# A change to a kernel

A Trainium2 kernel in raw Bass. Each change is traced through the code before it is run; then its result is given, and at the end why.

## The inputs

From the reference program:

~~~python
kernel_name = 'mk_seq_preln_d1_jaxref_r4_b1bb38'
~~~

The reference program's inputs, by name, type and shape:

~~~text
L0_attn_q_x: float32 [4, 2048, 256]
L0_attn_ln1_w: float32 [256]
L0_attn_ln1_b: float32 [256]
L0_attn_wq: float32 [256, 256]
L0_attn_bq: float32 [256]
L0_attn_wk: float32 [256, 256]
L0_attn_bk: float32 [256]
L0_attn_wv: float32 [256, 256]
L0_attn_bv: float32 [256]
L0_attn_wo: float32 [256, 256]
L0_attn_bo: float32 [256]
L0_attn_ln2_w: float32 [256]
L0_attn_ln2_b: float32 [256]
L0_attn_fc_w: float32 [256, 1024]
L0_attn_fc_b: float32 [1024]
L0_attn_proj_w: float32 [1024, 256]
L0_attn_proj_b: float32 [256]
L0_ffn_gate_w: float32 [8, 256]
L0_ffn_gate_b: float32 [8]
L0_ffn_expert_w: float32 [8, 256, 256]
L0_ffn_expert_b: float32 [8, 256]
~~~

## The kernel

This version passes the check below. Parts that the changes do not touch are left out, as marked.

~~~python
import numpy as np
from contextlib import ExitStack
import concourse.bass as bass
from concourse import mybir
BATCH, SEQ, D = 4, 2048, 256
H, HD = 16, 16
MLP = 4 * D
E = 8
TOP = 2
P = 128
NC = D // P
NM = MLP // P
T = 512
SUB = T // P
TILES = BATCH * SEQ // T
PER_BATCH = SEQ // T
RING = 4
XRING = 4
X2RING = 2
SLOTS = 4
NQ = 4
QT = T // NQ
TB = 4
TA = 2 * TB
GG = QT // TA
RG = 4
ROUNDS = GG // RG
K_PARTS, Q_PARTS = (0, 0, 1), (0, 1, 0)
KP = HD * len(K_PARTS)
TERMS = tuple(zip(K_PARTS, Q_PARTS))
EPS = 1e-5
DEN_EPS = 1e-6
LAG = {"L": 0, "DS": 0, "D1": 0, "X": 0, "D2": 0, "QK": 1, "VL": 1, "VT": 1, "B0": 1, "B9": 1, "Y": 2, "N": 2, "A2": 2, "R": 2,
       "H": 2, "J7": 3, "JA": 3, "XS": 4, "J2": 4, "Z": 4, "E": 4, "F1": 7, "F3": 7, "FX": 7, "XL": 7, "F2": 7}
FULL = ["L", "XS", "M1", "J2", "Y", "M2", "DS", "M3", "Z", "D1", "M4", "VL", "XL", "QK", "X", "E", "J7", "F1", "N", "D2", "A2", "F3",
        "FX", "R", "VT", "F2", "B0", "H", "B9", "JA"]
HEAD = ["L", "XS", "M1", "J2", "Y", "M2", "DS", "M3", "Z", "D1", "M4", "VL", "XL", "QK", "E", "X", "J7", "G", "N", "D2", "F1", "A2",
        "F3", "FX", "R", "VT", "F2", "B0", "H", "B9", "JA"]
def of_round(r):
    return "BC" if r[0] == "M" else r[0], int(r[1]) - 1
def rounds(name):
    out = {}
    for r in range(ROUNDS):
        c, b = {
            "pq_full0": (1, 0), "pq_free0": (1, 0), "pq_full1": (1, 0), "pq_free1": (1, 0), "rest_ready": (2, 0),
            "pt_free0": (0, r % 2 == 0), "pt_free1": (0, r % 2 == 1), "am_used": (0, 1),
            "ps_full0": (0, 2 * (r < ROUNDS - 1)), "ps_free0": (0, 2 * (r < ROUNDS - 1)),
            "ps_full1": (0, 2 * (r < ROUNDS - 1)), "ps_free1": (0, 2 * (r < ROUNDS - 1)),
            "nd_out": (0, 16 * (r == ROUNDS - 1)), "num_in": (0, 48 * (r == ROUNDS - 1)),
        }[name]
        out.update({f"B{r + 1}": int(b), f"C{r + 1}": c, f"M{r + 1}": int(b) + c})
    return out
INC = {
    "pt_full0": {"P": 1, "X": 1, "D2": 1, "VT": 1, "H": 1, "F2": 1, "G": 1},
    "pt_free0": {"P": 1, "X": 1, "D2": 1, "VT": 1, "H": 1, "F2": 1, "G": 1, **rounds("pt_free0")},
    "pt_full1": {"X": 1, "D2": 1, "VT": 1, "H": 1, "F2": 1},
    "pt_free1": {"X": 1, "D2": 1, "VT": 1, "H": 1, "F2": 1, **rounds("pt_free1")},
    "pq_full0": {"D2": 1, "F1": 1, "F3": 1, **rounds("pq_full0")},
    "pq_free0": {"D2": 1, "F1": 1, "F3": 1, **rounds("pq_free0")},
    "pq_full1": {"D2": 1, "F1": 1, "F3": 1, **rounds("pq_full1")},
    "pq_free1": {"D2": 1, "F1": 1, "F3": 1, **rounds("pq_free1")},
    "am_used": rounds("am_used"),
    "ps_full0": {"B0": 1, "B9": 1, "D2": 1, "A2": 1, "E": 1, "VT": 1, **rounds("ps_full0")},
    "ps_free0": {"B0": 1, "B9": 1, "D2": 1, "A2": 1, "E": 1, "VT": 1, **rounds("ps_free0")},
    "ps_full1": {"B0": 1, "B9": 1, "D2": 1, "A2": 1, "E": 1, "VT": 1, **rounds("ps_full1")},
    "ps_free1": {"B0": 1, "B9": 1, "D2": 1, "A2": 1, "E": 1, "VT": 1, **rounds("ps_free1")},
    "pj_full0": {"J7": 1}, "pj_free0": {"JA": 1}, "pj_full1": {"J7": 1}, "pj_free1": {"JA": 1},
    "x_in": {"L": 16},
    "x2_out": {"XS": 16}, "x2_in": {"XL": 16},
    "var_ready": {"DS": 1, "A2": 1}, "rstd_ready": {"DS": 1, "A2": 1},
    "varz_ready": {"J2": 1}, "rstdz_ready": {"J2": 1},
    "xhat_ready": {"D1": 1},
    "f_ready": {"D2": 2 * NC}, "hi_ready": {"D2": 2 * NC}, "lo_ready": {"D2": 2 * NC},
    "q_out": {"D2": 64}, "k_out": {"D2": 64}, "v_out": {"D2": 16},
    "q_in": {"QK": 64}, "k_in": {"QK": 64}, "v_in": {"VL": 16 * NQ},
    "nd_out": rounds("nd_out"), "num_in": rounds("num_in"),
    "attnT_ready": {"N": 1},
# ... lines 78 to 89 left out
class Place:
    def __init__(self, stage, i, base, rates):
        self.stage, self.i, self.base, self.rates = stage, i, base, rates
        self.t = i - LAG[stage] if stage in LAG else None
    def at(self, name, more=0):
        value = self.base.get(name, 0) + more
        for index, rate in self.rates:
            if rate.get(name, 0):
                value = index * rate[name] + value
        return value
def total(stages):
    out = {}
    for name, by in INC.items():
        out[name] = sum(by.get(s, 0) for s in stages)
    return out
def plus(a, b, times=1):
    return {k: a.get(k, 0) + times * b.get(k, 0) for k in INC}
def walk(eng, run):
    base = total(["P"])
    def stages(names, i, rates):
        nonlocal base
        for s in names:
            run(Place(s, i, base, rates))
            base = plus(base, total([s]))
    def loop(lo, hi, names):
        nonlocal base
        rate = total(names)
        at = base
        with eng.Fori(0, hi - lo) as k:
            stages(names, k + lo, [(k, rate)])
        base = plus(at, rate, hi - lo)
    first = ["L", "DS", "D1", "X", "D2"]
    second = ["QK", "VL", "VT", "B0", "B9"]
    late = ["XS", "J2", "Z", "E"]
    last = ["XL", "F1", "F3", "FX", "F2"]
    def without(names, *out):
        return [s for s in names if s not in out]
    stages(["L", "DS", "D1", "X", "D2"], 0, [])
    stages(["L", "DS", "D1", "VL", "QK", "X", "D2", "WS", "VT", "B0", "B9"], 1, [])
    stages([s.replace("M", "B") for s in without(FULL, "J7", "JA", *late, *last)], 2, [])
    stages(without(FULL, *late, *last), 3, [])
    loop(4, 7, without(FULL, *last))
    at, rate, head = base, total(FULL), total(HEAD)
    epoch = plus(head, rate, PER_BATCH - 1)
    with eng.Fori(0, 2) as e:
        stages(HEAD, e * PER_BATCH + 7, [(e, epoch)])
        with eng.Fori(0, PER_BATCH - 1) as k:
            stages(FULL, e * PER_BATCH + k + 8, [(e, epoch), (k, rate)])
# ... lines 138 to 144 left out
def build(nc, x, wqkv, wo, fcw, pjw, gw, ew, eb, cols, rows, ident_d, mask_d, out):
    f32 = mybir.dt.float32
    f32r = mybir.dt.float32r
    ALU = mybir.AluOpType
    ACT = mybir.ActivationFunctionType
    AX = mybir.AxisListType.X
    ctx = ExitStack()
    with ctx:
        def sb(name, shape, dt=f32):
            return ctx.enter_context(nc.sbuf_tensor(name, shape, dt))
        def sem(name):
            return ctx.enter_context(nc.semaphore(name))
        w_qkv = sb("w_qkv", [P, 3, NC, D])
# ... lines 158 to 163 left out
        NCOL = 4 * NC + 3 * NC + NM
        col = sb("col", [P, NCOL])
        ln1w, ln1b, ln2w, ln2b = (col[:, NC * n:NC * (n + 1)] for n in range(4))
        b_qkv = col[:, 8:8 + 3 * NC]
        b_fc = col[:, 8 + 3 * NC:8 + 3 * NC + NM]
        row = sb("row", [P, 2 * D + 2 * E])
        ident = sb("ident", [P, P])
        mask = sb("mask", [P, P])
        mhalf = sb("mhalf", [P, 2 * SUB])
        x_sb = sb("x_sb", [P, XRING, SUB, D])
# ... lines 174 to 176 left out
        w_fc32 = zT[:, 2:4].rearrange("p r c t -> p (r c t)").rearrange("p (c m) -> p c m", c=NC)
# ... lines 178 to 204 left out
        vb = sb("vb", [P, NQ * GG, 2 * HD])
# ... lines 206 to 209 left out
        vd = ot
# ... lines 211 to 223 left out
        choice_i = ctx.enter_context(nc.sbuf_tensor("choice_i", [P, 4], mybir.dt.int32))
        pt = [ctx.enter_context(nc.psum_tensor(f"pt{n}", [P, 512], f32)) for n in range(2)]
        pq = [ctx.enter_context(nc.psum_tensor(f"pq{n}", [P, 512], f32)) for n in range(2)]
        ps = [ctx.enter_context(nc.psum_tensor(f"ps{n}", [P, 512], f32)) for n in range(2)]
        pj = [ctx.enter_context(nc.psum_tensor(f"pj{n}", [P, 512], f32)) for n in range(2)]
        qk_dram = [nc.dram_tensor(f"scratch_{n}", (len(TERMS), 2, 2, D, QT), f32, kind="Internal").ap() for n in "qk"]
        x2_dram = nc.dram_tensor("scratch_x2", (TILES, P, SUB, D), f32, kind="Internal").ap()
        v_dram = nc.dram_tensor("scratch_v", (D, T), f32, kind="Internal").ap()
        nd_dram = nc.dram_tensor("scratch_nd", (NQ, 2 * HD, H, QT), f32, kind="Internal").ap()
        S = {name: sem(name) for name in INC}
        w_in = [sem(f"w_in{n}") for n in range(9)]
        fold_done = sem("fold_done")
        const_done = sem("const_done")
        split_done = sem("split_done")
        x_t = x.rearrange("(n s p) d -> n p s d", s=SUB, p=P)
        out_t = out.rearrange("(n s p) d -> n p s d", s=SUB, p=P)
        block = ctx.enter_context(nc.Block())
        held = sem("held")
        def waiter(eng, own=False):
            def wait(name, value):
                if not isinstance(value, int) or value > 0:
                    eng.wait_ge(S[name], value)
                    if own and not isinstance(value, int):
                        eng.sem_inc(held, 1)
            return wait
        def qk_bank(j):
            return (ps[j], f"ps_full{j}") if j < NC else (pt[j - NC], f"pt_full{j - NC}")
        def vt_bank(u):
            return (pt[u], f"pt_full{u}") if u < 2 else (ps[u - 2], f"ps_full{u - 2}")
        def more_chosen(eng):
            return eng.value_load(choice_i[0:1, TOP:TOP + 1], min_val=0, max_val=1)
        @block.sync
        def _(sp):
            wait = waiter(sp, own=True)
            for n, (dst, src) in enumerate([
                (ident[:, :], ident_d), (col[:, :], cols), (w_qkv[:, :, :, :], wqkv), (row[:, :], rows),
                (mask[:, :], mask_d), (w_fc32, fcw), (w_o32, wo), (w_pj32, pjw),
                (w_g[:, :, :], gw),
            ]):
                sp.dma_start(dst, src).then_inc(w_in[n], 16)
            def run(p):
                at = p.at
                if p.stage == "L":
                    for u in range(2):
                        wait(f"pj_free{u}", at(f"pj_free{u}"))
                    sp.dma_start(x_sb[:, p.t % XRING], x_t[p.t]).then_inc(S["x_in"], 16)
                if p.stage == "XS":
                    for u in range(2):
                        wait(f"pj_free{u}", at(f"pj_free{u}"))
                    sp.dma_start(x2_dram[p.t], x2_sb[:, p.t % X2RING]).then_inc(S["x2_out"], 16)
                if p.stage == "XL":
                    wait("x2_out", at("x2_out"))
                    wait("out_stored", at("out_stored"))
                    sp.dma_start(out_sb[:, :, :], x2_dram[p.t]).then_inc(S["x2_in"], 16)
                if p.stage == "D2":
                    for n, c in enumerate("qk"):
                        wait(f"{c}_in", at(f"{c}_in"))
                        for m in range(NC):
# ... lines 282 to 284 left out
                            for (lo, hi), src in ((both, part), (again, part[:, 0:NQ])):
                                dst = qk_dram[n][lo:hi].rearrange("w f q (c p) t -> c p (w f q) t", p=P)[m]
                                sp.dma_start(dst, src).then_inc(S[f"{c}_out"], 16)
                if p.stage == "VL":
                    wait("v_out", at("v_out"))
                    wait("nd_out", at("nd_out"))
                    if isinstance(p.t, int) and p.t == 0:
                        sp.wait_ge(const_done, 4)
                    for j in range(NQ):
                        src = v_dram.rearrange("(h d) (j t) -> j d h t", d=HD, j=NQ)
                        sp.dma_start(vd[32 * j:32 * j + HD], src[j]).then_inc(S["v_in"], 16)
                if p.stage == "QK":
                    for b in range(2):
                        wait(f"ps_full{b}", at(f"ps_full{b}"))
                    for n, c, dst in ((0, "q", qd), (1, "k", kd)):
                        wait(f"{c}_out", at(f"{c}_out"))
                        for f in range(2):
                            for q in range(2):
                                sp.dma_start(dst[64 * f:64 * f + KP, q].bitcast(f32),
                                             qk_dram[n][:, f, q].rearrange("w (d h) t -> w d (h t)", h=H)
                                             ).then_inc(S[f"{c}_in"], 16)
                if p.stage in ("B4", "M4"):
                    wait("pt_free0", at("pt_free0"))
                    wait("pt_free1", at("pt_free1", 1))
                    sp.dma_start(nd_dram.rearrange("j e h t -> (j e) (h t)"), ot[:, :, :].rearrange("p h t -> p (h t)")
                                 ).then_inc(S["nd_out"], 16)
                    wait("attnT_ready", at("attnT_ready"))
                    wait("nd_out", at("nd_out", 16))
                    for c, dst in ((0, num[:, 0]), (1, num[:, 1]), (2, den)):
                        src = nd_dram[:, P // H * c:P // H * (c + 1)].rearrange("j e h t -> (e h) j t")
                        sp.dma_start(dst.rearrange("p (j t) -> p j t", j=NQ), src).then_inc(S["num_in"], 16)
                if p.stage == "FX":
                    wait("choice_ready", at("choice_ready"))
                    more = more_chosen(sp)
                    with sp.If(more > 0):
                        with sp.Fori(0, E) as e:
                            sp.wait_ge(S["x_sum"], at("x_sum", 2 * e))
                            sp.sem_inc(held, 1)
                            sp.dma_start(w_x, ew[:, e]).then_inc(S["xw_in"], 16)
                            sp.dma_start(b_e[:, TOP], eb[:, e]).then_inc(S["xw_in"], 16)
                    with sp.Else():
                        sp.sem_inc(S["xw_in"], 32 * E)
                if p.stage == "F2":
                    for u in range(2):
                        wait(f"pt_free{u}", at(f"pt_free{u}", 1))
                    sp.dma_start(out_t[p.t], out_sb[:, :, :]).then_inc(S["out_stored"], 16)
            walk(sp, run)
            sp.wait_ge(S["out_stored"], 16 * (TILES + 1))
        @block.gpsimd
        def _(pool):
            wait = waiter(pool)
            nc.gpsimd.memset(mhalf[:, :], -0.5).then_inc(const_done, 1)
            nc.gpsimd.memset(vd[:, :, :], 0.0).then_inc(const_done, 1)
            nc.gpsimd.memset(vb[:, :, :], 1.0).then_inc(const_done, 1)
            nc.gpsimd.memset(held_act[:, :], 0.0).then_inc(const_done, 1)
            nc.gpsimd.memset(zero[:, :], 0.0).then_inc(const_done, 1)
            for j in range(NQ):
                nc.gpsimd.memset(den_eps[32 * j:32 * (j + 1)], DEN_EPS).then_inc(const_done, 1)
                pool.wait_ge(const_done, 6 + 2 * j)
                nc.gpsimd.memset(den_eps[32 * j:32 * j + HD], 0.0).then_inc(const_done, 1)
            pool.wait_ge(const_done, 5 + 2 * NQ)
            pool.wait_ge(w_in[3], 16)
            pool.sem_inc(S["s_ready"], 1)
            pool.sem_inc(S["acc_ready"], 1)
            pool.sem_inc(S["out_stored"], 16)
            for name in ("x_mm", "x_ge", "x_sum"):
                pool.sem_inc(S[name], 1)
            pool.sem_inc(S["xw_in"], 16)
            pool.sem_inc(S["chosen_in"], 16)
            def rows_of(lo):
                return row[:, lo:lo + D].unsqueeze(1).broadcast_to([P, SUB, D])
            def run(p):
                at = p.at
                if p.stage == "DS":
                    wait("var_ready", at("var_ready", 1))
                    nc.gpsimd.tensor_tensor(rs1[:, p.t % RING], var2[:, :, :],
                                            mhalf[:, :].rearrange("p (a s) -> p a s", a=2), ALU.pow).then_inc(S["rstd_ready"], 1)
                if p.stage == "Y":
                    wait("y_ready", at("y_ready", 1))
                    nc.gpsimd.tensor_tensor(x1[:, :, :], x1[:, :, :], rows_of(0), ALU.add).then_inc(S["yb_ready"], 1)
                    slot = x_sb[:, p.t % XRING]
                    nc.gpsimd.tensor_tensor(slot, slot, rows_of(D), ALU.add).then_inc(S["pool_chain"], 1)
                if p.stage == "A2":
                    slot = x_sb[:, p.t % XRING]
                    wait("var_ready", at("var_ready", 1))
                    nc.gpsimd.tensor_tensor(rs[:, :], var2[:, 0], mhalf[:, 0:SUB], ALU.pow).then_inc(S["rstd_ready"], 1)
                    for b in range(2):
                        wait(f"ps_free{b}", at(f"ps_free{b}", 1))
                    wait("pool_chain", at("pool_chain"))
                    pool.sem_inc(held, 1)
                    nc.gpsimd.tensor_tensor(slot, slot, x1[:, :, :], ALU.add).then_inc(S["s_ready"], 1)
                if p.stage == "J2":
                    wait("varz_ready", at("varz_ready", 1))
                    nc.gpsimd.tensor_tensor(rsz[:, :], varz[:, :], mhalf[:, 0:SUB], ALU.pow).then_inc(S["rstdz_ready"], 1)
            walk(pool, run)
        @block.scalar
        def _(act):
            wait = waiter(act)
            act.wait_ge(fold_done, 1)
            act.wait_ge(const_done, 5 + 2 * NQ)
            def run(p):
                at = p.at
                if p.stage == "X":
                    wait("rest_ready", at("rest_ready"))
                    wait("acc_ready", at("acc_ready"))
                    for c in range(NC):
                        wait(f"pt_full{c}", at(f"pt_full{c}", 1))
                        nc.scalar.activation(xhT[:, c], pt[c][:, :], ACT.Identity).then_inc(S[f"pt_free{c}"], 1)
                if p.stage == "D2":
                    nc.scalar.activation(held_act[:, 1:2], held_act[:, 0:1], ACT.Exp)
                    wait("acc_ready", at("acc_ready"))
                    wait("v_out", at("v_out"))
                    for m in range(NC):
                        wait(f"pq_full{m}", at(f"pq_full{m}", 1))
                        nc.scalar.activation(feat_v[:, m], pq[m][:, :], ACT.Identity,
                                             bias=b_qkv[:, 2 * NC + m:2 * NC + m + 1]).then_inc(S[f"pq_free{m}"], 1)
                    wait("v_in", at("v_in"))
                    for m in range(NC):
                        wait(f"pq_free{m}", at(f"pq_free{m}", 1))
                    act.dma_start(v_dram.rearrange("(c p) t -> p c t", p=P), feat_v[:, :, :]).then_inc(S["v_out"], 16)
                    wait("am_used", at("am_used"))
                    def rounded(j):
                        wait("f_ready", at("f_ready", j + 1))
                        src = (fq, fk)[j // NC][:, j % NC]
                        nc.scalar.activation(hidden[:, j, 0], src, ACT.Identity).then_inc(S["hi_ready"], 1)
                    for j in range(2 * NC):
                        bank, full = qk_bank(j)
                        wait(full, at(full, 1))
                        wait("f_ready", at("f_ready", max(j - 1, 0)))
                        nc.scalar.activation(expb[:, j % 2], bank[:, :], ACT.Exp, bias=b_qkv[:, j:j + 1])
                        nc.scalar.activation(relub[:, j % 2], bank[:, :], ACT.Relu,
                                             bias=b_qkv[:, j:j + 1]).then_inc(S[full.replace("full", "free")], 1)
                        if j:
                            rounded(j - 1)
                    rounded(2 * NC - 1)
                if p.stage == "VT":
                    for u in range(4):
                        bank, full = vt_bank(u)
                        wait(full, at(full, 1))
                        src = bank[:, :].rearrange("p (g j e) -> p j g e", g=4, j=NQ)[:, :, :, 0:HD]
                        dst = vb[:, :, :].rearrange("p (j g) e -> p j g e", j=NQ)[:, :, 4 * u:4 * u + 4, 0:HD]
                        nc.scalar.activation(dst, src, ACT.Identity).then_inc(S[full.replace("full", "free")], 1)
                if p.stage == "H":
                    for c in range(NC):
                        wait(f"pt_full{c}", at(f"pt_full{c}", 1))
                        nc.scalar.activation(hT[:, 0, c], pt[c][:, :], ACT.Identity).then_inc(S["h_round"], 1)
                if p.stage[0] in "BCM" and p.stage not in ("B0", "B9"):
                    parts, r = of_round(p.stage)
                    for u in range(2):
                        if "C" in parts:
                            m = 2 * r + u
                            wait(f"pq_full{u}", at(f"pq_full{u}", 1))
                            if m == 0:
                                wait("acc_ready", at("acc_ready"))
                                wait("q_out", at("q_out"))
                                wait("k_out", at("k_out"))
                            wait("rest_ready", at("rest_ready", u - 1 if r else 0))
                            nc.scalar.activation(gelub[:, u], pq[u][:, :], ACT.Gelu, bias=b_fc[:, m:m + 1])
                            nc.scalar.activation(hidden[:, m % SLOTS, 0], pq[u][:, :], ACT.Gelu,
                                                 bias=b_fc[:, m:m + 1]).then_inc(S[f"pq_free{u}"], 1)
                        if "B" in parts and u == 0:
                            wait("am_used", at("am_used", 1))
                            dst = ot[:, :, :].rearrange("p h (a g) -> p g (h a)", g=GG)
                            src = pt[r % 2][:, :].rearrange("p (g a) -> p g a", g=RG)
                            nc.scalar.activation(dst[:, RG * r:RG * (r + 1)], src, ACT.Identity,
                                                 bias=den_eps[:, :]).then_inc(S[f"pt_free{r % 2}"], 1)
                if p.stage == "E":
                    for c in range(NC):
                        wait(f"ps_full{c}", at(f"ps_full{c}", 1))
                        nc.scalar.activation(zT[:, p.t % RING, c], ps[c][:, :], ACT.Identity,
                                             accum_out=pooled[:, c, bass.ds(p.t % RING, 1)]).then_inc(S[f"ps_free{c}"], 1)
# ... lines 456 to 485 left out
                                act.wait_ge(S["x_mm"], at("x_mm", 2 * e + m + 1))
                                nc.scalar.activation(ge[:, m], pq[m][:, :], ACT.Gelu,
                                                     bias=b_e[:, TOP, m:m + 1]).then_inc(S["x_ge"], 1)
                    with act.Else():
                        act.sem_inc(S["x_ge"], 2 * E)
            walk(act, run)
        @block.vector
        def _(dve):
            wait = waiter(dve)
            dve.wait_ge(w_in[1], 16)
            dve.wait_ge(S["pt_full0"], 1)
            nc.vector.tensor_tensor(col[:, 8:8 + 3 * NC + NM], col[:, 8:8 + 3 * NC + NM],
                                    pt[0][:, 0:3 * NC + NM], ALU.add).then_inc(S["pt_free0"], 1)
            for n in range(3):
                for c in range(NC):
                    nc.vector.tensor_scalar(w_qkv[:, n, c], w_qkv[:, n, c], ln1w[:, c:c + 1], None, ALU.mult)
            for c in range(NC):
                last = nc.vector.tensor_scalar(w_fc32[:, c], w_fc32[:, c], ln2w[:, c:c + 1], None, ALU.mult)
            last.then_inc(fold_done, 1)
            dve.wait_ge(w_in[3], 16)
            dve.wait_ge(w_in[4], 16)
            dve.wait_ge(const_done, 4)
            def run(p):
                at = p.at
                links = [0]
                def link(ins):
                    links[0] += 1
                    ins.then_inc(S["dve_chain"], 1)
                    wait("dve_chain", at("dve_chain", links[0]))
                def transposed():
                    wait("pt_full0", at("pt_full0"))
                    wait("pt_full1", at("pt_full1"))
                def hold():
                    nc.vector.memset(held_at[:, :], 0.0)
                def stats(src, into):
                    hold()
                    for s in range(SUB):
                        last = nc.vector.bn_stats(stat[:, s], src[:, s])
                    link(last)
                    hold()
                    for s in range(SUB):
                        last = nc.vector.bn_aggr(into[:, s], stat[:, s])
                    link(last)
                def normed(dst, src, mean, rstd):
                    for s in range(SUB):
                        last = nc.vector.tensor_scalar(dst[:, s], src[:, s], mean(s), rstd(s), ALU.subtract, ALU.mult)
                    return last
                if p.stage in ("DS", "D1", "Y"):
                    slot = p.t % XRING
                    m1 = mv1[:, p.t % RING]
                    r1 = rs1[:, p.t % RING]
                if p.stage == "DS":
                    wait("x_in", at("x_in"))
                    stats(x_sb[:, slot], mv)
                    nc.vector.tensor_copy(m1, mv[:, :, :])
                    nc.vector.tensor_scalar(var2[:, 0], mv[:, :, 1], 1.0 + EPS, EPS * EPS, ALU.mult, ALU.add)
                    nc.vector.tensor_scalar(var2[:, 1], mv[:, :, 1], EPS, None, ALU.add).then_inc(S["var_ready"], 1)
                if p.stage == "D1":
                    wait("rstd_ready", at("rstd_ready"))
                    transposed()
                    wait("lo_ready", at("lo_ready"))
                    normed(xhat, x_sb[:, slot], lambda s: m1[:, s, 0:1], lambda s: r1[:, 0, s:s + 1]).then_inc(S["xhat_ready"], 1)
                if p.stage == "WS":
                    dve.wait_ge(fold_done, 1)
                    dve.wait_ge(w_in[6], 16)
                    dve.wait_ge(w_in[7], 16)
                    for n, (w, w32) in enumerate(((w_o, w_o32), (w_fc, w_fc32), (w_pj, w_pj32))):
                        nc.vector.tensor_copy(w[:, 0], w32).then_inc(split_done, 1)
                        dve.wait_ge(split_done, 2 * n + 1)
                        nc.vector.tensor_tensor(w[:, 1], w32, w[:, 0].bitcast(f32), ALU.subtract).then_inc(split_done, 1)
                if p.stage == "D2":
                    def rest(j):
                        wait("hi_ready", at("hi_ready", j + 1))
                        src = (fq, fk)[j // NC][:, j % NC]
                        nc.vector.tensor_tensor(hidden[:, j, 1], src, hidden[:, j, 0].bitcast(f32),
                                                ALU.subtract).then_inc(S["lo_ready"], 1)
                    for j in range(2 * NC):
                        _, full = qk_bank(j)
                        free = full.replace("full", "free")
                        wait(free, at(free, 1))
                        nc.vector.scalar_tensor_tensor((fq, fk)[j // NC][:, j % NC], expb[:, j % 2], 1.0, relub[:, j % 2],
                                                       ALU.min, ALU.add).then_inc(S["f_ready"], 1)
                        if j:
                            rest(j - 1)
                    rest(2 * NC - 1)
                def masked(h, k):
                    for b in range(2):
                        wait(f"ps_full{b}", at(f"ps_full{b}", k))
                        nc.vector.tensor_tensor(am[:, 2 * b + h].rearrange("p (g n) -> p g n", n=P),
                                                ps[b][:, :].rearrange("p (g n) -> p g n", n=P),
                                                mask[:, :].unsqueeze(1).broadcast_to([P, RG, P]),
                                                ALU.mult).then_inc(S[f"ps_free{b}"], 1)
                if p.stage == "B0":
                    wait("f_ready", at("f_ready"))
# ... lines 580 to 592 left out
                if p.stage == "H":
                    for c in range(NC):
                        wait("h_round", at("h_round", c + 1))
                        nc.vector.tensor_tensor(hT[:, 1, c], pt[c][:, :], hT[:, 0, c].bitcast(f32),
                                                ALU.subtract).then_inc(S[f"pt_free{c}"], 1)
                if p.stage == "N":
                    wait("num_in", at("num_in"))
# ... lines 600 to 603 left out
                if p.stage == "Y":
                    wait("s_ready", at("s_ready"))
                    wait("h_ready", at("h_ready"))
                    normed(x1, x_sb[:, slot], lambda s: m1[:, s, 0:1], lambda s: r1[:, 1, s:s + 1]).then_inc(S["y_ready"], 1)
                if p.stage == "A2":
                    wait("yb_ready", at("yb_ready"))
# ... lines 610 to 641 left out
                if p.stage == "G":
# ... lines 643 to 649 left out
                    link(nc.vector.scalar_tensor_tensor(g8[:, LOGIT], pt[0][:, 0:E], 1.0 / SEQ, row[:, 2 * D:2 * D + E],
                                                        ALU.mult, ALU.add))
                    nc.vector.memset(held_at[:, :], 0.0).then_inc(S["pt_free0"], 1)
                    link(nc.vector.max(g8[:, TOP8], g8[:, LOGIT]))
                    nc.vector.tensor_scalar(g8[:, SHIFTED], g8[:, LOGIT], g8[:, TOP8, 0:1], None,
# ... lines 655 to 677 left out
                if p.stage == "F1":
                    wait("gate_ready", at("gate_ready"))
                    for m in range(NC):
                        wait(f"pq_free{m}", at(f"pq_free{m}", 1))
                        nc.vector.tensor_scalar(acc[:, m], ge[:, m], gtop[:, 0:1], None, ALU.mult).then_inc(S["acc_ready"], 1)
                if p.stage == "F3":
                    for m in range(NC):
                        wait(f"pq_free{m}", at(f"pq_free{m}", 1))
                        wait("acc_ready", at("acc_ready", m))
                        nc.vector.scalar_tensor_tensor(acc[:, m], ge3[:, m], gtop[:, 1:2], acc[:, m],
                                                       ALU.mult, ALU.add).then_inc(S["acc_ready"], 1)
                if p.stage == "FX":
                    more = more_chosen(dve)
                    with dve.If(more > 0):
                        with dve.Fori(0, E) as e:
                            for m in range(NC):
                                dve.wait_ge(S["x_ge"], at("x_ge", 2 * e + m + 1))
                                nc.vector.scalar_tensor_tensor(acc[:, m], ge[:, m], g8[:, REST, bass.ds(e, 1)], acc[:, m],
                                                               ALU.mult, ALU.add).then_inc(S["x_sum"], 1)
                    with dve.Else():
                        dve.sem_inc(S["x_sum"], 2 * E)
                if p.stage == "F2":
                    wait("x2_in", at("x2_in"))
                    for u in range(2):
                        wait(f"pt_full{u}", at(f"pt_full{u}", 1))
                        o = out_sb[:, 2 * u:2 * u + 2]
                        nc.vector.tensor_tensor(o, pt[u][:, :].rearrange("p (s d) -> p s d", d=D), o,
                                                ALU.add).then_inc(S[f"pt_free{u}"], 1)
            walk(dve, run)
        @block.tensor
        def _(pe):
            wait = waiter(pe)
            for n in (0, 1, 2, 5):
                pe.wait_ge(w_in[n], 16)
            for n in range(3 * NC + NM):
                for c in range(NC):
                    if n < 3 * NC:
                        w, b = w_qkv[:, n // NC, c, P * (n % NC):P * (n % NC + 1)], ln1b[:, c:c + 1]
                    else:
                        w, b = w_fc32[:, c, P * (n - 3 * NC):P * (n - 3 * NC + 1)], ln2b[:, c:c + 1]
                    last = nc.tensor.matmul(pt[0][:, n:n + 1], w, b, start=(c == 0), stop=(c == NC - 1))
            last.then_inc(S["pt_full0"], 1)
            pe.wait_ge(fold_done, 1)
            for n in range(6, 9):
                pe.wait_ge(w_in[n], 16)
            def run(p):
                at = p.at
                def bank_q(n, k):
                    wait(f"pq_free{n}", at(f"pq_free{n}", k))
                def transposed(bank, src, c):
                    for s in range(SUB):
                        last = nc.tensor.transpose(bank[:, P * s:P * (s + 1)], src[:, s, P * c:P * (c + 1)], ident[:, :])
                    return last
                def transposes(src):
                    for c in range(NC):
                        wait(f"pt_free{c}", at(f"pt_free{c}"))
                        transposed(pt[c], src, c).then_inc(S[f"pt_full{c}"], 1)
                def expert(w, m):
                    for c in range(NC):
                        last = nc.tensor.matmul(pq[m][:, :], w[:, c, P * m:P * (m + 1)], zT[:, p.t % RING, c],
                                                start=(c == 0), stop=(c == NC - 1))
                    return last
                def copied(k):
                    for c in range(2):
                        wait(f"pt_free{c}", at(f"pt_free{c}", k))
                if p.stage == "X":
                    wait("xhat_ready", at("xhat_ready"))
                    transposes(xhat)
                if p.stage == "D2":
                    copied(0)
                    for j in (4, 5, 0, 1, 2, 3):
                        bank, full = (pq[j % 2], f"pq_full{j % 2}") if j >= 2 * NC else qk_bank(j)
                        free = full.replace("full", "free")
                        wait(free, at(free))
                        for c in range(NC):
                            last = nc.tensor.matmul(bank[:, :], w_qkv[:, j // NC, c, P * (j % NC):P * (j % NC + 1)],
                                                    xhT[:, c], start=(c == 0), stop=(c == NC - 1))
                        last.then_inc(S[full], 1)
                if p.stage == "VT":
                    wait("v_in", at("v_in"))
                    for u in range(4):
                        bank, full = vt_bank(u)
                        free = full.replace("full", "free")
                        wait(free, at(free))
                        for g in range(4):
                            last = nc.tensor.transpose(bank[:, P * g:P * (g + 1)],
                                                       vd[:, :, :].rearrange("p h t -> p (h t)")[:, 4 * u + g::GG], ident[:, :])
                        last.then_inc(S[full], 1)
                def scores(r, h):
                    def group(src, j, g):
                        return src[64 * (j // 2):64 * (j // 2) + KP, j % 2, RG * r + g::GG]
                    for g in range(RG):
                        for j in (h, h + 2):
                            last = nc.tensor.matmul(ps[j // 2][:, P * g:P * (g + 1)], group(kd, j, g), group(qd, j, g),
                                                    start=True, stop=True)
                            if g == RG - 1:
                                last.then_inc(S[f"ps_full{j // 2}"], 1)
                def weighted(r):
                    for g in range(RG):
                        for j in range(NQ):
                            last = nc.tensor.matmul(pt[r % 2][32 * j:32 * j + 32, P * g:P * (g + 1)], vb[:, GG * j + RG * r + g],
                                                    am[:, j, P * g:P * (g + 1)], start=True, stop=True)
                    last.then_inc(S["am_used"], 1)
# ... lines 781 to 794 left out
                def up(m):
                    bank_q(m % 2, 0)
                    if m == 0:
                        wait("h_round", at("h_round"))
                        copied(0)
                    order = [(a, b, c) for a, cb in ((0, (0, 1)), (1, (0,))) for c in range(NC) for b in cb]
                    for n, (a, b, c) in enumerate(order):
                        last = nc.tensor.matmul(pq[m % 2][:, :], w_fc[:, b, c, P * m:P * (m + 1)], hT[:, a, c],
                                                start=(n == 0), stop=(n == len(order) - 1))
                    last.then_inc(S[f"pq_full{m % 2}"], 1)
# ... lines 805 to 811 left out
                elif p.stage[0] in "BCM":
                    parts, r = of_round(p.stage)
                    for u in range(2):
                        if "C" in parts:
                            up(2 * r + u)
                        if "B" in parts and u == 0:
                            for c in (0, 1) if r == 0 else (r % 2,):
                                wait(f"pt_free{c}", at(f"pt_free{c}"))
                            for b in range(2):
                                wait(f"ps_free{b}", at(f"ps_free{b}"))
# ... lines 822 to 890 left out
def kernel(**inputs):
# ... lines 892 to 894 left out
    def chunks(w):
        return np.moveaxis(w.reshape(-1, P, *w.shape[1:]), 1, 0)
    def heads_inner(w):
        return np.swapaxes(w.reshape(*w.shape[:-1], H, HD), -1, -2).reshape(w.shape)
    arrays = {
# ... lines 900 to 909 left out
        "rows": np.tile(np.concatenate([get["attn_bo"], get["attn_proj_b"], get["ffn_gate_b"],
# ... lines 911 to 916 left out
    for name, a in arrays.items():
        a = np.ascontiguousarray(a)
        maps[f"in_{name}"] = a
        args.append(nc.dram_tensor(f"in_{name}", a.shape, mybir.dt.from_np(a.dtype), kind="ExternalInput").ap())
    out = nc.dram_tensor("out", (BATCH * SEQ, D), mybir.dt.float32, kind="ExternalOutput").ap()
# ... lines 922 to 925 left out
~~~

## The check

Each version is built for the chip and then run in the instruction-level simulator with its race detector on. The run must end, and the outputs must be finite and agree with the reference within bounds. A version can fail by a data race, a semaphore race, a deadlock, NaN or inf, wrong values, a read of memory that it has not written, or a refusal by the build. The simulator fills memory that was never written with NaN and refuses most reads of bytes that still belong to an earlier tile.

## Change 1, to the kernel above

~~~diff
--- before.py
+++ after.py
@@ -51,8 +51,8 @@
         out.update({f"B{r + 1}": int(b), f"C{r + 1}": c, f"M{r + 1}": int(b) + c})
     return out
 INC = {
-    "pt_full0": {"P": 1, "X": 1, "D2": 1, "VT": 1, "H": 1, "F2": 1, "G": 1},
-    "pt_free0": {"P": 1, "X": 1, "D2": 1, "VT": 1, "H": 1, "F2": 1, "G": 1, **rounds("pt_free0")},
+    "pt_full0": {"W1": 1, "WS": 1, "X": 1, "D2": 1, "VT": 1, "H": 1, "F2": 1, "G": 1},
+    "pt_free0": {"W1": 1, "WS": 1, "X": 1, "D2": 1, "VT": 1, "H": 1, "F2": 1, "G": 1, **rounds("pt_free0")},
     "pt_full1": {"X": 1, "D2": 1, "VT": 1, "H": 1, "F2": 1},
     "pt_free1": {"X": 1, "D2": 1, "VT": 1, "H": 1, "F2": 1, **rounds("pt_free1")},
     "pq_full0": {"D2": 1, "F1": 1, "F3": 1, **rounds("pq_full0")},
@@ -60,12 +60,12 @@
     "pq_full1": {"D2": 1, "F1": 1, "F3": 1, **rounds("pq_full1")},
     "pq_free1": {"D2": 1, "F1": 1, "F3": 1, **rounds("pq_free1")},
     "am_used": rounds("am_used"),
-    "ps_full0": {"B0": 1, "B9": 1, "D2": 1, "A2": 1, "E": 1, "VT": 1, **rounds("ps_full0")},
-    "ps_free0": {"B0": 1, "B9": 1, "D2": 1, "A2": 1, "E": 1, "VT": 1, **rounds("ps_free0")},
-    "ps_full1": {"B0": 1, "B9": 1, "D2": 1, "A2": 1, "E": 1, "VT": 1, **rounds("ps_full1")},
-    "ps_free1": {"B0": 1, "B9": 1, "D2": 1, "A2": 1, "E": 1, "VT": 1, **rounds("ps_free1")},
+    "ps_full0": {"B0": 1, "B9": 1, "D2": 1, "A2": 1, "E": 1, **rounds("ps_full0")},
+    "ps_free0": {"B0": 1, "B9": 1, "D2": 1, "A2": 1, "E": 1, **rounds("ps_free0")},
+    "ps_full1": {"B0": 1, "B9": 1, "D2": 1, "A2": 1, "E": 1, **rounds("ps_full1")},
+    "ps_free1": {"B0": 1, "B9": 1, "D2": 1, "A2": 1, "E": 1, **rounds("ps_free1")},
     "pj_full0": {"J7": 1}, "pj_free0": {"JA": 1}, "pj_full1": {"J7": 1}, "pj_free1": {"JA": 1},
-    "x_in": {"L": 16},
+    "x_in": {"P": 16, "L": 16},
     "x2_out": {"XS": 16}, "x2_in": {"XL": 16},
     "var_ready": {"DS": 1, "A2": 1}, "rstd_ready": {"DS": 1, "A2": 1},
     "varz_ready": {"J2": 1}, "rstdz_ready": {"J2": 1},
@@ -124,8 +124,10 @@
     last = ["XL", "F1", "F3", "FX", "F2"]
     def without(names, *out):
         return [s for s in names if s not in out]
-    stages(["L", "DS", "D1", "X", "D2"], 0, [])
-    stages(["L", "DS", "D1", "VL", "QK", "X", "D2", "WS", "VT", "B0", "B9"], 1, [])
+    stages(["DS"], 0, [])
+    stages(["L"], 1, [])
+    stages(["D1", "W1", "X", "D2"], 0, [])
+    stages(["DS", "D1", "VL", "QK", "X", "D2", "WS", "VT", "B0", "B9"], 1, [])
     stages([s.replace("M", "B") for s in without(FULL, "J7", "JA", *late, *last)], 2, [])
     stages(without(FULL, *late, *last), 3, [])
     loop(4, 7, without(FULL, *last))
@@ -248,13 +250,12 @@
             return wait
         def qk_bank(j):
             return (ps[j], f"ps_full{j}") if j < NC else (pt[j - NC], f"pt_full{j - NC}")
-        def vt_bank(u):
-            return (pt[u], f"pt_full{u}") if u < 2 else (ps[u - 2], f"ps_full{u - 2}")
         def more_chosen(eng):
             return eng.value_load(choice_i[0:1, TOP:TOP + 1], min_val=0, max_val=1)
         @block.sync
         def _(sp):
             wait = waiter(sp, own=True)
+            sp.dma_start(x_sb[:, 0], x_t[0]).then_inc(S["x_in"], 16)
             for n, (dst, src) in enumerate([
                 (ident[:, :], ident_d), (col[:, :], cols), (w_qkv[:, :, :, :], wqkv), (row[:, :], rows),
                 (mask[:, :], mask_d), (w_fc32, fcw), (w_o32, wo), (w_pj32, pjw),
@@ -292,7 +293,7 @@
                         sp.wait_ge(const_done, 4)
                     for j in range(NQ):
                         src = v_dram.rearrange("(h d) (j t) -> j d h t", d=HD, j=NQ)
-                        sp.dma_start(vd[32 * j:32 * j + HD], src[j]).then_inc(S["v_in"], 16)
+                        sp.dma_start(vd[j:NQ * HD:NQ], src[j]).then_inc(S["v_in"], 16)
                 if p.stage == "QK":
                     for b in range(2):
                         wait(f"ps_full{b}", at(f"ps_full{b}"))
@@ -301,7 +302,7 @@
                         for f in range(2):
                             for q in range(2):
                                 sp.dma_start(dst[64 * f:64 * f + KP, q].bitcast(f32),
-                                             qk_dram[n][:, f, q].rearrange("w (d h) t -> w d (h t)", h=H)
+                                             qk_dram[n][:, f, q].rearrange("w (d h) t -> d w (h t)", h=H)
                                              ).then_inc(S[f"{c}_in"], 16)
                 if p.stage in ("B4", "M4"):
                     wait("pt_free0", at("pt_free0"))
@@ -418,12 +419,11 @@
                             rounded(j - 1)
                     rounded(2 * NC - 1)
                 if p.stage == "VT":
-                    for u in range(4):
-                        bank, full = vt_bank(u)
-                        wait(full, at(full, 1))
-                        src = bank[:, :].rearrange("p (g j e) -> p j g e", g=4, j=NQ)[:, :, :, 0:HD]
-                        dst = vb[:, :, :].rearrange("p (j g) e -> p j g e", j=NQ)[:, :, 4 * u:4 * u + 4, 0:HD]
-                        nc.scalar.activation(dst, src, ACT.Identity).then_inc(S[full.replace("full", "free")], 1)
+                    for u in range(2):
+                        wait(f"pt_full{u}", at(f"pt_full{u}", 1))
+                        src = pt[u][:, :].rearrange("p (g d j) -> p j g d", d=HD, j=NQ)
+                        dst = vb[:, :, :].rearrange("p (j g) e -> p j g e", j=NQ)[:, :, GG // 2 * u:GG // 2 * (u + 1), 0:HD]
+                        nc.scalar.activation(dst, src, ACT.Identity).then_inc(S[f"pt_free{u}"], 1)
                 if p.stage == "H":
                     for c in range(NC):
                         wait(f"pt_full{c}", at(f"pt_full{c}", 1))
@@ -492,19 +492,6 @@
         @block.vector
         def _(dve):
             wait = waiter(dve)
-            dve.wait_ge(w_in[1], 16)
-            dve.wait_ge(S["pt_full0"], 1)
-            nc.vector.tensor_tensor(col[:, 8:8 + 3 * NC + NM], col[:, 8:8 + 3 * NC + NM],
-                                    pt[0][:, 0:3 * NC + NM], ALU.add).then_inc(S["pt_free0"], 1)
-            for n in range(3):
-                for c in range(NC):
-                    nc.vector.tensor_scalar(w_qkv[:, n, c], w_qkv[:, n, c], ln1w[:, c:c + 1], None, ALU.mult)
-            for c in range(NC):
-                last = nc.vector.tensor_scalar(w_fc32[:, c], w_fc32[:, c], ln2w[:, c:c + 1], None, ALU.mult)
-            last.then_inc(fold_done, 1)
-            dve.wait_ge(w_in[3], 16)
-            dve.wait_ge(w_in[4], 16)
-            dve.wait_ge(const_done, 4)
             def run(p):
                 at = p.at
                 links = [0]
@@ -545,8 +532,24 @@
                     transposed()
                     wait("lo_ready", at("lo_ready"))
                     normed(xhat, x_sb[:, slot], lambda s: m1[:, s, 0:1], lambda s: r1[:, 0, s:s + 1]).then_inc(S["xhat_ready"], 1)
+                if p.stage == "W1":
+                    dve.wait_ge(w_in[1], 16)
+                    dve.wait_ge(const_done, 4)
+                    wait("pt_full0", at("pt_full0", 1))
+                    nc.vector.tensor_tensor(b_qkv, b_qkv, pt[0][:, 0:3 * NC], ALU.add).then_inc(S["pt_free0"], 1)
+                    for n in range(3):
+                        for c in range(NC):
+                            last = nc.vector.tensor_scalar(w_qkv[:, n, c], w_qkv[:, n, c], ln1w[:, c:c + 1], None, ALU.mult)
+                    last.then_inc(fold_done, 1)
                 if p.stage == "WS":
-                    dve.wait_ge(fold_done, 1)
+                    wait("pt_full0", at("pt_full0", 1))
+                    nc.vector.tensor_tensor(b_fc, b_fc, pt[0][:, 0:NM], ALU.add).then_inc(S["pt_free0"], 1)
+                    for c in range(NC):
+                        last = nc.vector.tensor_scalar(w_fc32[:, c], w_fc32[:, c], ln2w[:, c:c + 1], None, ALU.mult)
+                    last.then_inc(fold_done, 1)
+                    dve.wait_ge(fold_done, 2)
+                    dve.wait_ge(w_in[3], 16)
+                    dve.wait_ge(w_in[4], 16)
                     dve.wait_ge(w_in[6], 16)
                     dve.wait_ge(w_in[7], 16)
                     for n, (w, w32) in enumerate(((w_o, w_o32), (w_fc, w_fc32), (w_pj, w_pj32))):
@@ -707,18 +710,7 @@
         @block.tensor
         def _(pe):
             wait = waiter(pe)
-            for n in (0, 1, 2, 5):
-                pe.wait_ge(w_in[n], 16)
-            for n in range(3 * NC + NM):
-                for c in range(NC):
-                    if n < 3 * NC:
-                        w, b = w_qkv[:, n // NC, c, P * (n % NC):P * (n % NC + 1)], ln1b[:, c:c + 1]
-                    else:
-                        w, b = w_fc32[:, c, P * (n - 3 * NC):P * (n - 3 * NC + 1)], ln2b[:, c:c + 1]
-                    last = nc.tensor.matmul(pt[0][:, n:n + 1], w, b, start=(c == 0), stop=(c == NC - 1))
-            last.then_inc(S["pt_full0"], 1)
-            pe.wait_ge(fold_done, 1)
-            for n in range(6, 9):
+            for n in range(3):
                 pe.wait_ge(w_in[n], 16)
             def run(p):
                 at = p.at
@@ -740,6 +732,22 @@
                 def copied(k):
                     for c in range(2):
                         wait(f"pt_free{c}", at(f"pt_free{c}", k))
+                if p.stage == "W1":
+                    for n in range(3 * NC):
+                        for c in range(NC):
+                            last = nc.tensor.matmul(pt[0][:, n:n + 1], w_qkv[:, n // NC, c, P * (n % NC):P * (n % NC + 1)],
+                                                    ln1b[:, c:c + 1], start=(c == 0), stop=(c == NC - 1))
+                    last.then_inc(S["pt_full0"], 1)
+                    pe.wait_ge(fold_done, 1)
+                if p.stage == "WS":
+                    for n in range(5, 9):
+                        pe.wait_ge(w_in[n], 16)
+                    wait("pt_free0", at("pt_free0"))
+                    for n in range(NM):
+                        for c in range(NC):
+                            last = nc.tensor.matmul(pt[0][:, n:n + 1], w_fc32[:, c, P * n:P * (n + 1)], ln2b[:, c:c + 1],
+                                                    start=(c == 0), stop=(c == NC - 1))
+                    last.then_inc(S["pt_full0"], 1)
                 if p.stage == "X":
                     wait("xhat_ready", at("xhat_ready"))
                     transposes(xhat)
@@ -755,14 +763,12 @@
                         last.then_inc(S[full], 1)
                 if p.stage == "VT":
                     wait("v_in", at("v_in"))
-                    for u in range(4):
-                        bank, full = vt_bank(u)
-                        free = full.replace("full", "free")
-                        wait(free, at(free))
-                        for g in range(4):
-                            last = nc.tensor.transpose(bank[:, P * g:P * (g + 1)],
-                                                       vd[:, :, :].rearrange("p h t -> p (h t)")[:, 4 * u + g::GG], ident[:, :])
-                        last.then_inc(S[full], 1)
+                    rows, n = vd[0:NQ * HD].rearrange("p h t -> p (h t)"), NQ * HD
+                    for u in range(2):
+                        wait(f"pt_free{u}", at(f"pt_free{u}"))
+                        for g in range(GG // 2):
+                            last = nc.tensor.transpose(pt[u][:, n * g:n * (g + 1)], rows[:, GG // 2 * u + g::GG], ident[0:n, 0:n])
+                        last.then_inc(S[f"pt_full{u}"], 1)
                 def scores(r, h):
                     def group(src, j, g):
                         return src[64 * (j // 2):64 * (j // 2) + KP, j % 2, RG * r + g::GG]
~~~

### Trace

1. The hunks in order.
- `INC`: `pt_full0`/`pt_free0` lose P and gain W1 and WS; all four `ps_*` entries lose VT; `x_in` gains `"P": 16`.
- `walk`: `["DS"]` at 0, `["L"]` at 1, `["D1","W1","X","D2"]` at 0, then i=1 without L.
- `vt_bank` removed.
- SP: a DMA of `x_t[0]` into `x_sb[:, 0]` on `x_in`, placed before the nine weight loads.
- VL: destination rows `j:64:4` of `vd`.
- QK: source order `d w (h t)`.
- ACT VT: two banks, order `(g d j)`.
- DVE: the prologue moves to W1 (qkv fold) and WS (fc fold, `fold_done` 2).
- PE: the prologue is split the same way; VT transposes 64 rows into `pt` only.

2. Counts of `pt_full0`/`pt_free0`. At D1(0) the base is 0, so `transposed()` waits on nothing, and nothing has been issued that it would need. W1: PE writes `pt[0][:, 0:6]` and increments to 1; DVE waits `at(...,1)` = 1, adds, and brings `pt_free0` to 1. X(0) on PE waits `pt_free0` at 1. X(0), D2(0), X(1), D2(1) bring both to 5. WS: PE waits 5, writes columns 0:8, goes to 6; DVE waits 6 and frees 6. VT waits 6, and ACT waits `pt_full0` at 7. Every increment has its entry.

3. Can the split prologue deadlock? DVE runs DS(0), D1(0), W1. DS(0) needs `x_in`; D1 needs Pool's `rstd_ready`; Pool needs `w_in[3]`, its own memsets and DVE's `var_ready` from DS(0). PE needs `w_in[0..2]` for W1 and then waits `fold_done` 1. ACT starts with `fold_done` 1 and `const_done` 13. Each is supplied by a DMA or by an engine whose own waits are met by signals sent earlier, so there is no cycle.

4. Does the weight fold overwrite bytes still being read? PE's last W1 matmul carries `pt_full0`, and matmuls complete in program order; DVE waits for it before scaling `w_qkv`. PE reads the scaled weights only after `fold_done` 1, attached to the sixth scaling. WS repeats this on `w_fc32`, with PE having waited `w_in[5]`. `b_qkv` is added before `fold_done` 1, which ACT waits on. `b_fc` is added before `pt_free0` reaches 6, PE's VT waits for that, and ACT's VT waits for PE, so the Gelu at i=3 is behind it. The splits follow `dve.wait_ge(fold_done, 2)`.

5. Moved waits. `row` (`w_in[3]`) and `mask` (`w_in[4]`) are now awaited in WS. Among the printed lines, DVE touches `mask` first in `masked`, used from B0 on, and `row` in G; both follow WS. DS and D1 use `col`-free data: `x_sb`, `mv`, `stat`. W1 waits `w_in[1]` before `b_qkv` and `ln1w`.

6. VL and VT layout. QT = 128, GG = 16. `src[j]` is [16, 16, 128]; `vd[j:64:4]` has 16 rows, j + 4d. For j=0..3 this covers rows 0..63 exactly once, so all 64 transposed rows are fresh. The partition step is in dim 0 of a DMA. PE takes columns `8u + g::16`, 128 of them, giving [128, 64] at columns 64g; g=7 ends at 512, one bank. Column 64g + 4d + j matches `(g d j)`. The destination is `vb` groups 8u..8u+7 for each j: u=0 gives 0..7, u=1 gives 8..15. `ident[0:64, 0:64]` matches K = 64. The values match the old layout.

7. Is `vd` (alias `ot`) reused safely? VL waits `nd_out`. ACT writes `ot` in the B rounds only after having waited `pt_full0` and `pt_full1` of VT in its own stream, so both transposes are done. With VT off `ps`, B0's scores wait `ps_free` of D2 at i=1 and of A2 from i=2 on, and the tables dropped VT on both sides.

8. QK order. Partition w*16+d becomes d*3+w, for q and k alike, since the loop applies the same source expression to both. `scores` contracts over those 48 partitions, so an equal permutation leaves the sum unchanged. The source now has [16, 3, 2048] elements against [48, 2048], an equal count.

9. `x_in`. The SP stream now is: DMA `x_t[0]` → `x_sb[:, 0]`, +16 on `x_in`; nine DMAs on separate `w_in[n]`; stage DS(0), in which SP has no branch; then stage L at i=1. L waits `pj_free0` and `pj_free1` at 0, which `waiter` skips because of `value > 0`. It issues `x_t[1]` → `x_sb[:, 1]`, again `.then_inc(S["x_in"], 16)`. Nothing between the two DMAs waits on SP.

10. What does DVE wait for? At DS(0) the base is `total(["P"])`, so `wait("x_in", at("x_in"))` is a wait for 16. Two DMAs are in flight on that semaphore. Can the second one's increments meet the 16? The Trainium skill's page "DMA: Bandwidth & Descriptors" says completion is not FIFO per issuing engine, and that two in-flight DMAs sharing one semaphore can let a wait pass before the first has landed. Eight engine increments from each would give 16 with half of `x_sb[:, 0]` missing.

11. Was this ordered before the change? L(0) was issued, then SP entered D2(0), which stores `fq`/`fk` parts to `qk_dram`. The lines that form `part` and any wait there are left out, but this data comes from DS(0) downstream, so a correct store had to follow DVE's wait on `x_in`. L(1) stood after that. The new list moves L(1) ahead of D2(0), and placing "DS" before "L" in `walk` puts no instruction on SP. The order is lost.

12. Does anything else save it? The nine weight loads lie between the two but are not awaited by SP. Pool and `held` take no part. DVE's next `x_in` wait is at DS(1), for 32, where both are summed and the total is sound; only the wait for 16 is open. Later L stages are behind SP's waits in D2, QK and the rounds.

13. Weighing. The layouts, PSUM counts and fold ordering close. The one open fault is the wait for 16 on `x_in`, which increments of either of two unordered DMAs can meet; it comes at the very first DVE stage. It would also let `bn_stats` read `x_sb[:, 0]` too early, but what is met first is the ambiguous wait itself. Simulated timing may deliver them in order, yet a race detector judges the ordering. The forecast is a semaphore race.

Verdict before the run: it fails with a semaphore race (chance of passing: 17 in 100).

### Result

The version failed with a semaphore race.

~~~text
SemaphoreRace: SP (I-62) increments semaphore 117:x_in from 16 to 32 and is not ordered after DVE (I-3099)'s wait for it >= 16, which can be met by SP (I-52) (incremented it to 16) and also by this update: on hardware the wait may pass after either.
~~~

## Trying a fix

Steps 9 to 11 found it: I-62 is stage L's load at i=1, I-52 the early load of `x_t[0]`, I-3099 the wait at DS(0). A separate semaphore for the early load cures it and keeps both loads early; delaying L(1) would undo that.

~~~diff
--- before.py
+++ after.py
@@ -66,5 +66,5 @@
     "ps_free1": {"B0": 1, "B9": 1, "D2": 1, "A2": 1, "E": 1, **rounds("ps_free1")},
     "pj_full0": {"J7": 1}, "pj_free0": {"JA": 1}, "pj_full1": {"J7": 1}, "pj_free1": {"JA": 1},
-    "x_in": {"P": 16, "L": 16},
+    "x_in": {"L": 16},
     "x2_out": {"XS": 16}, "x2_in": {"XL": 16},
     "var_ready": {"DS": 1, "A2": 1}, "rstd_ready": {"DS": 1, "A2": 1},
@@ -237,4 +237,5 @@
         fold_done = sem("fold_done")
         const_done = sem("const_done")
+        x0_in = sem("x0_in")
         split_done = sem("split_done")
         x_t = x.rearrange("(n s p) d -> n p s d", s=SUB, p=P)
@@ -256,5 +257,5 @@
         def _(sp):
             wait = waiter(sp, own=True)
-            sp.dma_start(x_sb[:, 0], x_t[0]).then_inc(S["x_in"], 16)
+            sp.dma_start(x_sb[:, 0], x_t[0]).then_inc(x0_in, 16)
             for n, (dst, src) in enumerate([
                 (ident[:, :], ident_d), (col[:, :], cols), (w_qkv[:, :, :, :], wqkv), (row[:, :], rows),
@@ -523,4 +524,6 @@
                     r1 = rs1[:, p.t % RING]
                 if p.stage == "DS":
+                    if isinstance(p.t, int) and p.t == 0:
+                        dve.wait_ge(x0_in, 16)
                     wait("x_in", at("x_in"))
                     stats(x_sb[:, slot], mv)
~~~

Only one DMA ever increments `x0_in`, so the wait at DS(0) has one source. `x_in` starts at 0, L(1) brings it to 16 and DS(1) waits for 16; L(2) stands behind SP's D2(1), whose left-out waits likely order it after DS(1), as before. The table loses the same 16. The risks are one more semaphore and a fault in the moved folds or the new VT layout that the first message hid; neither shows in the printed lines. Chance of passing: 83 in 100.

The patched version passed the check.

The run confirms that the race on `x_in` is gone and that the changed layouts, folds and counts pass together; no hunk was run alone, and the patched version was not run on a chip. The patch cures the fault: each wait counts its own load. It adds no wait to SP, so both loads stay early, at the price of one semaphore. That D2(1) holds L(2) back stays a guess at left-out lines, marked as likely. The printed code shows no other place to mend.

## Why change 1 failed

The rule behind the message: an increment that a wait for at least a count did not count has to be ordered after that wait, or after the increments it counted. SP's second load had neither order. In the kernel before the change, L(1) stood behind SP's D2(0), whose stores carry data that descends from DVE's wait; the lines that form `part` are left out. The Trainium skill's page "DMA: Bandwidth & Descriptors" supports harm on a chip: two DMAs in flight on one semaphore can fill the count together, so `bn_stats` could read a partly landed `x_sb[:, 0]` (not run).

The trace in hindsight. The forecast of the failure was right. Steps 9 to 11 decided it. Recounted: W1, X, D2, X, D2 bring `pt_free0` to 5 and WS to 6; `const_done` reaches 13; DS(1) waits for 32 in the failing version and for 16 in the patched version. Step 11 rested partly on left-out lines for the old order, and said so. The early `bn_stats` read in step 13 has the same cause. The patched version keeps the `vd`, QK, VT and fold changes of steps 2 to 8 as they were, so its pass settles those doubts for the simulator.

To carry over. When a load is hoisted to the head of a DMA queue and the next load on the same semaphore moves up with it, check that the second load's increment is ordered after the wait for the first, or after the increments which that wait counts, or that each in-flight load has its own semaphore.
